# A change to a kernel

A Trainium2 kernel in raw Bass. Each change is traced through the code before it is run; then its result is given, and at the end why.

## The inputs

From the reference program:

~~~python
kernel_name = 'mk_perceiver_d2_seqx_r8_3d9806'
~~~

The reference program's inputs, by name, type and shape:

~~~text
x: float32 [32, 32, 128]
ctx_1024: float32 [32, 257, 128]
L0_attn_Wk: float32 [128, 128]
L0_attn_Wv: float32 [128, 128]
L0_attn_Wr: float32 [128, 128]
L0_attn_Wo: float32 [128, 128]
L0_attn_time_decay: float32 [128]
L0_attn_time_first: float32 [128]
L0_attn_time_mix_key: float32 [128]
L0_attn_time_mix_value: float32 [128]
L0_attn_time_mix_receptance: float32 [128]
L0_ffn_shared_up: float32 [512, 128]
L0_ffn_shared_gate: float32 [512, 128]
L0_ffn_shared_down: float32 [128, 512]
L0_ffn_routed_up: float32 [7, 512, 128]
L0_ffn_routed_gate: float32 [7, 512, 128]
L0_ffn_routed_down: float32 [7, 128, 512]
L0_ffn_router_w: float32 [7, 128]
L1_xattn_w1: float32 [128, 512]
L1_xattn_b1: float32 [512]
L1_xattn_w2: float32 [512, 128]
L1_xattn_b2: float32 [128]
L1_xattn_g1: float32 [128]
L1_xattn_beta1: float32 [128]
L1_xattn_g2: float32 [128]
L1_xattn_beta2: float32 [128]
L1_xattn_g3: float32 [128]
L1_xattn_beta3: float32 [128]
L1_attn_Wq: float32 [128, 128]
L1_attn_bq: float32 [128]
L1_attn_Wk: float32 [128, 128]
L1_attn_bk: float32 [128]
L1_attn_Wv: float32 [128, 128]
L1_attn_bv: float32 [128]
L1_attn_Wo: float32 [128, 128]
L1_attn_bo: float32 [128]
L1_attn_Whel: float32 [16, 64, 8]
L1_attn_bhel: float32 [16, 64]
L1_ffn_gate: float32 [128, 16]
L1_ffn_W1: float32 [16, 128, 256]
L1_ffn_b1: float32 [16, 256]
L1_ffn_W2: float32 [16, 256, 128]
L1_ffn_b2: float32 [16, 128]
~~~

## The kernel

This version passes the check below. Parts that the changes do not touch are left out, as marked.

~~~python
import math
from contextlib import ExitStack
import concourse.bass as bass
from concourse import mybir
F32 = mybir.dt.float32
F32R = mybir.dt.float32r
BF16 = mybir.dt.bfloat16
I32 = mybir.dt.int32
ALU = mybir.AluOpType
ACT = mybir.ActivationFunctionType
AX = mybir.AxisListType
P = 128
NSEQ, T, D = 32, 32, 128
NT = NSEQ * T // P
HT = NT // 2
HN = HT * P
SPT = P // T
SPH = SPT * HT
S = 257
EPS = 1e-5
NE0, FF0, TOP0 = 8, 512, 2
NE1, FF1, TOP1 = 16, 256, 3
FFD = 512
NH, HD, HP = 16, 8, 32
# ... lines 25 to 28 left out
VECS = [("tmk", 1), ("tmv", 1), ("tmr", 1), ("td", 1), ("tf", 1), ("db1", FFD // P), ("bqE", 2), ("bkE", 2), ("bqD", 4), ("bkD", 4),
        ("b1m", NE1 * FF1 // P)]
MATS = [("Wk", D), ("Wv", D), ("Wr", D), ("Wo", D), ("router", NE0 - 1), ("dw1", FFD), ("dw2", FFD),
# ... lines 32 to 36 left out
def offsets(table):
    at, out = 0, {}
# ... lines 39 to 42 left out
VEC_AT, VEC_W = offsets(VECS)
MAT_AT, MAT_W = offsets(MATS)
ROW_AT, ROW_W = offsets(ROWS)
CON_AT, CON_W = offsets(CONSTS)
def build(nc, d):
    with ExitStack() as ctx:
        def sb(name, shape, dt=F32):
            return ctx.enter_context(nc.sbuf_tensor(name, shape, dt))
        def sem(name):
            return ctx.enter_context(nc.semaphore(name))
        turn = [ctx.enter_context(nc.psum_tensor(f"turn{k}", [P, 512], F32)) for k in range(2)]
        pair = [ctx.enter_context(nc.psum_tensor(f"pair{k}", [P, 2, 512], F32)) for k in range(3)]
        bank = [turn[k][:, :] for k in range(2)] + [pair[k][:, j, :] for k in range(3) for j in range(2)]
        vec = sb("vec", [P, VEC_W])
        mat = sb("mat", [P, MAT_W])
# ... lines 58 to 65 left out
        Y = sb("Y", [P, NT, D])
        Y2b = sb("Y2b", [P, NT * D + 8])
        Y2 = Y2b[:, 0:NT * D].rearrange("p (t h) -> p t h", t=NT)
        YT = sb("YT", [P, NT * P])
        st = sb("st", [P, NT, 6])
        mv = sb("mv", [P, NT, 2])
        ve, ry, rt = sb("ve", [P, NT]), sb("ry", [P, NT]), sb("rt", [P, NT])
# ... lines 73 to 78 stand in the diff
        arena_r = sb("arena_r", [P, NSEQ * (S + 2 * D)], F32R)
        zT = arena[:, 0:NSEQ * S].rearrange("p (b s) -> p b s", s=S)
        z = arena[:, NSEQ * S:NSEQ * (S + 2 * D)].rearrange("p (b c h) -> p b c h", c=2, h=D)
        zkey = sb("zkey", [P, NT, D])
        pkey = sb("pkey", [P, NT])
        work = sb("work", [P, 18 * HN + 8])
        W0C, W1C = 3 * FF0, 2 * 2 * FF1
# ... lines 86 to 90 left out
        wraw = sb("wraw", [P, W0C])
        wh = [sb(f"wh{k}", [P, W0C], F32R) for k in range(2)]
        wl = [sb(f"wl{k}", [P, W0C], F32R) for k in range(2)]
        xch = [sb(f"xch{k}", [P, HN], F32R) for k in range(2)]
        xcl = [sb(f"xcl{k}", [P, HN], F32R) for k in range(2)]
        ph = [sb(f"ph{k}", [P, HN], F32R) for k in range(2)]
        pl = [sb(f"pl{k}", [P, HN], F32R) for k in range(2)]
        def slot(k, n=1):
            return work[:, k * HN:(k + n) * HN]
        def vcol(name, k=0, n=1):
            return vec[:, VEC_AT[name][0] + k:VEC_AT[name][0] + k + n]
        def mcol(name, k=0, n=None):
            a, w = MAT_AT[name]
            return mat[:, a + k:a + k + (w if n is None else n)]
        def rcol(name):
            return row[:, ROW_AT[name][0]:ROW_AT[name][0] + D]
        def ccol(name):
            return con[:, CON_AT[name][0]:CON_AT[name][0] + CON_AT[name][1]]
        def half(buf, h):
            return buf[:, h * HT:(h + 1) * HT, :].rearrange("p t h -> p (t h)")
        def yt(h):
            return YT[:, h * HN:(h + 1) * HN]
        def blk(ap, i):
            return ap[:, i * P:(i + 1) * P]
        ident = ccol("ident")
# ... lines 116 to 125 left out
        mix_w = lambda s, g: work[:, 13 * HN + (3 * s + g) * D:13 * HN + (3 * s + g + 1) * D]
        act_out = [slot(1), slot(2)]
        moe_copy = lambda h: slot(5 + h)
        g3f = work[0:3 * NE1, 7 * HN:9 * HN]
        sprob, spT, smask = (lambda h: slot(11 + h)), (lambda h: slot(13 + h)), (lambda h: slot(15 + h))
        hid = lambda h: slot(4 * h, 4)
# ... lines 132 to 140 stand in the diff
        oT = lambda h: slot(16)
        hsum, hm = (lambda u: hstat[:, 16 * (u % 2):16 * (u % 2) + 16]), hstat[:, 32:48]
# ... lines 143 to 160 stand in the diff
        zT_loaded, z_loaded = ([sem(f"{n}_loaded{t}") for t in range(NT)] for n in ("zT", "z"))
        rw_loaded = sem("rw_loaded")
        dve_step, act_step, pool_step = sem("dve_step"), sem("act_step"), sem("pool_step")
        const_ready = sem("const_ready")
        eps_ready, n_var, n_inv = sem("eps_ready"), sem("n_var"), sem("n_inv")
        tok_ready = sem("tok_ready")
        tr_done = sem("tr_done")
        feat_ready = sem("feat_ready")
        y_hi, y_lo, y_lo2 = sem("y_hi"), sem("y_lo"), sem("y_lo2")
        c_scores, c_max, c_probs, c_key, c_ptr, c_pT, c_out, c_x = (
            sem("c_" + n) for n in ("scores", "max", "probs", "key", "ptr", "pT", "out", "x"))
        k_turned, k_seq, k_spread, k_key = (sem("k_" + n) for n in ("turned", "seq", "spread", "key"))
        r_decay = sem("r_decay")
        r_omt, r_w, r_kvr, r_er, r_arg, r_relu, r_exp, r_rw, r_out = (
            sem("r_" + n) for n in ("omt", "w", "kvr", "er", "arg", "relu", "exp", "rw", "out"))
        m_logits, m_shift, m_exp, m_parts, m_gT, m_g3, m_gf = (
            sem("m_" + n) for n in ("logits", "shift", "exp", "parts", "gT", "g3", "gf"))
        LOGITS, MIXED_OUT = [bank[0], bank[6]], [bank[2], bank[6]]
# ... lines 179 to 187 stand in the diff
            "wload", "whi", "wsplit", "gbc", "xcm", "xch", "xcp", "gate", "mm", "act", "mul", "hi", "prod", "down",
            "copied", "back", "x")} for k in range(2)]
        stored = sem("stored")
# ... lines 191 to 201 left out
        WC = FF0
        WCH0, WCH1 = W0C // WC, W1C // WC
# ... lines 204 to 215 left out
        def _(sp):
            xv = d["x"].rearrange("(t p) h -> p t h", p=P)
            sp.dma_start(X[:, :, :], xv).then_inc(x_loaded, 16)
            sp.dma_start(con[:, :], d["con"]).then_inc(con_loaded, 16)
            sp.dma_start(zlast[:, :], d["zlast"].rearrange("s t h -> s (t h)")).then_inc(zl_loaded, 16)
            for t in range(NT):
                sp.dma_start(zT[:, SPT * t:SPT * t + SPT, :], d["zT"][t]).then_inc(zT_loaded[t], 16)
                sp.dma_start(z[:, SPT * t:SPT * t + SPT, :, :], d["z"][t]).then_inc(z_loaded[t], 16)
            sp.dma_start(vec[:, :], d["vec"]).then_inc(rw_loaded, 16)
# ... lines 225 to 238 stand in the diff
                with sp.Fori(1, n) as e:
                    sp.wait_ge(m["wsplit"], (WCH0, WCH1)[k] * e)
                    sp.dma_start(wraw[:, 0:cols], w[bass.ds(e, 1), :, :].rearrange("e p n -> p (e n)"))\
                        .then_inc(m["wload"], 16)
            ov = d["out"].rearrange("(t p) h -> p t h", p=P)
            for h in range(2):
                sp.wait_ge(moe[1]["x"], h + 1)
                sp.dma_start(ov[:, h * HT:(h + 1) * HT, :], X[:, h * HT:(h + 1) * HT, :]).then_inc(stored, 16)
            sp.wait_ge(stored, 32)
        @block.tensor
        def _(pe):
            turns = [0]
            def turn4(src):
                n = turns[0]
                turns[0] += 1
                pe.wait_ge(tok_ready, n + 1)
                if n >= 2:
                    pe.wait_ge(feat_ready, n - 1)
                for i in range(HT):
                    last = pe.transpose(blk(bank[n % 2], i), src(i), ident)
                last.then_inc(tr_done, 1)
                return n + 1
            def mm3(out, ah, al, bh, bl, start, stop):
                pe.matmul(out, ah, bh, start=start, stop=False)
                pe.matmul(out, ah, bl, start=False, stop=False)
                return pe.matmul(out, al, bh, start=False, stop=stop)
# ... lines 265 to 324 left out
            def moe0():
# ... lines 326 to 333 left out
                def gate(i, q):
                    k, h, f = STEPS0[q % len(STEPS0)]
                    pe.wait_ge(m["act"], len(STEPS0) * i + q + FREE0["act"])
                    a, cols = slice(f * P, (f + 1) * P), slice(h * HN, (h + 1) * HN)
# ... lines 338 to 343 left out
                def shared_value(q):
                    cols = slice(STEPS0[q][1] * HN, (STEPS0[q][1] + 1) * HN)
# ... lines 346 to 395 left out
            def moe1():
# ... lines 397 to 405 left out
                def up(i, q):
                    k, h, f = STEPS1[q % len(STEPS1)]
                    base = len(STEPS1) * i
                    cols = slice(h * HN, (h + 1) * HN)
# ... lines 410 to 515 left out
            for h in range(2):
# ... lines 517 to 519 left out
                for f in range(FFD // P):
# ... lines 521 to 525 left out
                    pe.matmul(bank[2 + u % 2], blk(mcol("dw1"), f), yt(h), start=True, stop=True).then_inc(f_h, 1)
                pe.wait_ge(f_relu, (h + 1) * (FFD // P))
                pe.wait_ge(c_pT, 2 * NT)
                for i in range(HT):
                    for f in range(FFD // P):
# ... lines 531 to 577 stand in the diff
                    pe.wait_ge(h_norm, 4 * u + 4)
                    pe.wait_ge(h_dq, u + 1)
                    pe.wait_ge(h_dk, u + 1)
                if 2 * u + p == 0:
                    pe.wait_ge(h_vb, HT)
                if 2 * u + p >= 1:
                    pe.wait_ge(h_sxa, 2 * u + p)
                    pe.wait_ge(h_sxd, 2 * u + p)
# ... lines 586 to 600 stand in the diff
                    pe.wait_ge(feat_ready, 17)
                for i in range(HT):
                    last = pe.transpose(blk(bank[0], i), blk(ex(u), i), ident)
                last.then_inc(h_et, 1)
            def weigh_values(u):
# ... lines 606 to 616 stand in the diff
                    last = pe.matmul(blk(bank[1], i), blk(ets(u), i), blk(vb(h * HT + i), g), start=True, stop=True)
                last.then_inc(h_pv, 1)
            def values(t, b):
                by_slot = mcol("WvT").rearrange("p (g s x) -> p s g x", g=4, s=4)
                for s in range(4):
                    for j in range(SPT):
                        c = (t * SPT + j) * T
                        last = pe.matmul(b[32 * s:32 * s + 32, 32 * j:32 * j + 32], YT[:, c:c + T], by_slot[:, s],
                                         start=True, stop=True)
                last.then_inc(h_v, 1)
            def turn_results(h):
                if h == 0:
                    pe.wait_ge(h_ets, 5)
                turn4(lambda i: Y[:, h * HT + i, :])
            def project_out(h):
                if h == 0:
                    pe.wait_ge(h_o, 5)
                pe.wait_ge(feat_ready, 17 + h)
                for i in range(HT):
# ... lines 636 to 687 stand in the diff
                if h == 1:
                    pe.wait_ge(h_x, 2)
                n = turn4(lambda i: Y[:, h * HT + i, :])
                pe.wait_ge(feat_ready, n)
# ... lines 692 to 694 left out
        def _(act):
            count = {"turn": 0, "step": 0, "norm": 0}
            def step(ins):
                count["step"] += 1
                ins.then_inc(act_step, 1)
                act.wait_ge(act_step, count["step"])
            def copy_turned(dst):
                n = count["turn"]
                count["turn"] += 1
                act.wait_ge(tr_done, n + 1)
                act.activation(dst, bank[n % 2], ACT.Copy).then_inc(feat_ready, 1)
# ... lines 706 to 715 left out
            def weights_hi(m, load, k, c, free):
# ... lines 717 to 719 left out
                cols = slice(c * WC, (c + 1) * WC)
                act.activation(wh[k][:, cols], wraw[:, cols], ACT.Copy).then_inc(m["whi"], 1)
            scale = float(D) ** -0.5
# ... lines 723 to 810 left out
            for h in range(2):
                act.wait_ge(a_masked, h + 1)
                for i in range(HT):
                    t = h * HT + i
                    last = act.activation(blk(sprob(h), i), blk(smask(h), i), ACT.Exp, bias=nmx[:, t:t + 1],
                                          scale=scale, accum_out=ssum[:, t:t + 1])
# ... lines 817 to 830 left out
            for h in range(2):
                copy_turned(yt(h))
                act.wait_ge(c_key, 2 * NT)
                for f in range(FFD // P):
                    u = h * (FFD // P) + f
                    act.wait_ge(f_h, u + 1)
                    act.activation(hid(h)[:, f * HN:(f + 1) * HN], bank[2 + u % 2], ACT.Relu,
                                   bias=vcol("db1", f)).then_inc(f_relu, 1)
                    if f == 0:
                        inverse_std(1 - h)
            def squares(m):
                if m >= 2:
                    act.wait_ge(h_n2, m - 1)
                for j in range(2):
                    n = 2 * m + j
                    act.wait_ge(h_hel, n + 1)
                    act.activation(sq(m)[:, j * HN:(j + 1) * HN], bank[2 + n % 4], ACT.Square).then_inc(h_sq, 1)
            def inverse(m):
                act.wait_ge(h_n2, m + 1)
                step(act.activation(n2(m), n2(m), ACT.Ln, scale=float(2 ** 20), bias=lntiny[:, :]))
                act.activation(n2(m), n2(m), ACT.Exp, scale=-0.5, bias=(cq, ck)[m % 2][:, :]).then_inc(h_inv, 1)
            def extract(u, p):
                act.wait_ge(h_s, 2 * u + p + 1)
                if u >= 2:
                    act.wait_ge(h_exp, u - 1)
                for j in (2, 3):
# ... lines 857 to 894 stand in the diff
                        act.wait_ge(h_pv, u - 3)
                    act.activation(ets(u - 2), bank[0], ACT.Copy).then_inc(h_ets, 1)
                if u < len(HEL):
# ... lines 898 to 913 stand in the diff
            round_turned(0)
            m = moe[1]
            act.sem_inc(m["act"], FREE1["act"])
            inverse_std(1)
            copy_turned(yt(1))
# ... lines 919 to 921 left out
            def relu(i, q):
# ... lines 923 to 928 left out
                at = 4 * NF1 * i + (VEC_AT["b1m"][0] + q // (2 * NF1) * NF1 + f)
# ... lines 930 to 949 left out
        def _(pool):
            pool.memset(zerob[:, :], 0.0)
            pool.memset(cq[:, :], LN2 * 10 + math.log(QF))
# ... lines 953 to 958 stand in the diff
            pool.tensor_copy(selb[:, :], con[:, CON_AT["sel0"][0]:CON_AT["sel1"][0] + CON_AT["sel1"][1]])\
                .then_inc(pool_step, 1)
            pool.wait_ge(pool_step, 1)
            pool.memset(omt[:, :], 1.0).then_inc(r_omt, 1)
# ... lines 963 to 969 stand in the diff
                c = slice(h * HN, (h + 1) * HN)
                pool.tensor_tensor(yTl[:, c], YT[:, c], yTh[:, c].bitcast(F32), ALU.subtract).then_inc(y_lo, 1)
            def weights_lo(m, nch, load, k):
                for c in range(nch):
                    cols = slice(c * WC, (c + 1) * WC)
                    pool.wait_ge(m["whi"], nch * load + c + 1)
                    pool.tensor_tensor(wl[k][:, cols], wraw[:, cols], wh[k][:, cols].bitcast(F32), ALU.subtract)\
                        .then_inc(m["wsplit"], 1)
            def pool_body0(i, last):
                weights_lo(moe[0], WCH0, 2 * i + 1, 1)
                if not last:
                    weights_lo(moe[0], WCH0, 2 * i + 2, 0)
            weights_lo(moe[0], WCH0, 0, 0)
            y_rest(0, 1)
# ... lines 984 to 1005 stand in the diff
                    pool.wait_ge(h_norm, 2 * m - 2)
                s4 = sq(m).rearrange("p (j c m) -> p j c m", j=2, c=2)
                pool.tensor_tensor(n2(m).rearrange("p (j m) -> p j m", j=2), s4[:, :, 0], s4[:, :, 1], ALU.add)\
                    .then_inc(h_n2, 1)
            def pair_hi(src, k, c):
                cols = slice(c * WC, (c + 1) * WC)
                own_wait(pool)
                pool.tensor_copy(wh[1 - k][:, cols], src[:, cols]).then_inc(moe[1]["whi"], 1)
            def pair_lo(src, load, k, c):
                cols = slice(c * WC, (c + 1) * WC)
                pool.wait_ge(moe[1]["whi"], WCH1 * load + c + 1)
# ... lines 1017 to 1025 stand in the diff
                    pair_hi(first_pair, 0, m - 7)
                if m in (9, 10):
                    pair_lo(first_pair, 0, 0, m - 9)
            def split_pair(load, k, free):
                pool.wait_ge(moe[1]["wload"], 16 * load + 16)
                pool.wait_ge(moe[1]["down"], free)
# ... lines 1032 to 1043 left out
        def _(dve):
            count = {"step": 0, "norm": 0}
            def step(ins):
                count["step"] += 1
                ins.then_inc(dve_step, 1)
                dve.wait_ge(dve_step, count["step"])
# ... lines 1050 to 1152 left out
            def routing_parts(w, call, meanwhile=None):
# ... lines 1154 to 1162 left out
                for h in range(2):
                    dve.wait_ge(m_gT, 2 * call + h + 1)
                    src = GATES_T[call][h][0:3 * w, 0:HN]
                    c = slice(h * HN, (h + 1) * HN)
                    dve.tensor_copy(g3b[0:3 * w, c], src).then_inc(m_g3, 1)
            def add_experts(m, h):
                dve.wait_ge(m["back"], h + 1)
# ... lines 1170 to 1175 stand in the diff
                if t == 5:
                    dve.wait_ge(c_x, HT)
                    var[0] = statistics((0,), X)
                if t == NT:
                    normal((0,), X, Y, var[0])
# ... lines 1181 to 1306 left out
            def other_norms(t):
                if t == 0:
                    norm1(1, var[1])
                if t == 6:
                    dve.wait_ge(c_x, NT + HT)
# ... lines 1312 to 1333 stand in the diff
                return statistics((h,), Y2)
            def decoder_end(h, n):
# ... lines 1336 to 1360 stand in the diff
                    dve.wait_ge(h_exp, u - 1)
                for j in (0, 1):
                    rows = slice(T * j, T * j + T)
                    last = dve.tensor_copy(own_scores(u, p, rows), own_banks(rows))
                last.then_inc(h_sxd, 1)
            def normalise(m):
                dve.wait_ge(h_inv, m + 1)
                if m >= 4:
                    dve.wait_ge(h_s, 2 * (m // 2) - 2)
                for j in range(2):
                    n = 2 * m + j
                    inv = n2(m)[:, j * 256:(j + 1) * 256].rearrange("p (b s) -> p b s", s=T // 2)
# ... lines 1373 to 1377 left out
            def value_blocks(t, b):
                dve.wait_ge(h_v, HT if t < HT else t // 2 * 2 + 2)
                keep = ccol("slot4").rearrange("p (a s x) -> p a s x", a=1, s=4).to_broadcast([P, 4, 4, HD])
                for j in range(SPT):
                    v = b[:, 32 * j:32 * j + 32].rearrange("p (g a x) -> p g a x", g=4, a=1).to_broadcast([P, 4, 4, HD])
                    last = dve.tensor_tensor(vb(t).rearrange("p (g b s x) -> p b g s x", g=4, b=4, s=4)[:, j], v, keep,
                                             ALU.mult)
                last.then_inc(h_vb, 1)
            def softmax_shift(u):
                dve.wait_ge(h_sxd, 2 * u + 2)
                dve.wait_ge(h_sxa, 2 * u + 2)
                s3 = sx(u).rearrange("p (g t) -> p g t", t=T)
                step(dve.tensor_reduce(hm, s3, AX.X, ALU.max))
                top = hm.rearrange("p (g a) -> p g a", a=1).to_broadcast([P, NH, T])
                dve.tensor_tensor(s3, s3, top, ALU.subtract).then_inc(h_sub, 1)
# ... lines 1393 to 1397 left out
            def result(u):
# ... lines 1399 to 1401 left out
                for j in range(SPT):
                    rows = slice(T * j, T * j + T)
                    inv = hsum(u)[rows, :].rearrange("p (i s a) -> p i s a", i=4, a=1).to_broadcast([T, HT, 4, HD])
# ... lines 1405 to 1407 left out
                last.then_inc(h_o, 1)
                if g == 3:
                    dve.wait_ge(h_o, u + 1)
                    v = Y[:, h * HT:(h + 1) * HT, :]
                    dve.tensor_tensor(v, v, along("bv"), ALU.add).then_inc(tok_ready, 1)
                    xv = X[:, h * HT:(h + 1) * HT, :]
                    step(dve.tensor_tensor(xv, xv, along("bo"), ALU.add))
# ... lines 1415 to 1457 stand in the diff
            dve.sem_inc(m["mul"], FREE1["mul"])
            dve.sem_inc(m["prod"], FREE1["prod"])
            dve.wait_ge(h_x, 2)
            layernorm((1,), X, Y)
# ... lines 1462 to 1486 left out
def kernel(**inputs):
# ... lines 1488 to 1499 left out
    def strips(m):
# ... lines 1501 to 1506 left out
    whel = np.zeros((2, 8, HD, NH // 2, 2, 2, 2, HP), f32)
    bhel = np.zeros((2, 2, HP, NH // 2, 2), f32)
    for u in range(NH // 2):
        for j in range(2):
            hd = 2 * u + j
# ... lines 1512 to 1515 left out
    whel = whel.reshape(P, -1)
    bhel = bhel.reshape(P, -1)
    hbias = np.zeros((34, 3 * FF0), f32)
# ... lines 1519 to 1526 left out
            "bqD": strips(a["L1_attn_bq"][:, None]).reshape(4, P).T, "bkD": strips(a["L1_attn_bk"][:, None]).reshape(4, P).T,
# ... lines 1528 to 1532 left out
            "WkD": strips(a["L1_attn_Wk"]), "gate": a["L1_ffn_gate"]}
    rows = {"g1": a["L1_xattn_g1"], "be1": a["L1_xattn_beta1"], "g2": a["L1_xattn_g2"], "be2": a["L1_xattn_beta2"],
# ... lines 1535 to 1580 left out
~~~

## The check

Each version is built for the chip and then run in the instruction-level simulator with its race detector on. The run must end, and the outputs must be finite and agree with the reference within bounds. A version can fail by a data race, a semaphore race, a deadlock, NaN or inf, wrong values, a read of memory that it has not written, or a refusal by the build. The simulator fills memory that was never written with NaN and refuses most reads of bytes that still belong to an earlier tile.

## Change 1, to the kernel above

~~~diff
--- before.py
+++ after.py
@@ -73,6 +73,7 @@
         nmx, ssum = sb("nmx", [P, NT]), sb("ssum", [P, NT])
         omt, tdn, step_bias = sb("omt", [P, 3]), sb("tdn", [P, 1]), sb("step_bias", [P, 2])
         hstat, lntiny = sb("hstat", [P, 48]), sb("lntiny", [P, 1])
+        hc = sb("hc", [P, 24])
         eps = sb("eps", [P, 1])
         with nc.sbuf_tensor("arena", [P, NSEQ * (S + 2 * D)], F32) as arena:
             pass
@@ -132,9 +133,14 @@
         HEL = [(u // 4, u % 4) for u in range(8)]
         aslot = lambda k: arena[:, k * HN:(k + 1) * HN]
         rot = lambda n: aslot(n % 8)
-        dot_q, dot_k = (lambda u: aslot(8 + u % 2)), (lambda u, k: aslot(10 + 2 * k + u % 2))
+        dot_q, dot_k = (lambda u: aslot(8 + u % 3)), (lambda u: aslot(11 + u % 3))
         rslot = lambda k: arena_r[:, k * HN:(k + 1) * HN]
-        qe_h, qe_l = (lambda h, w: rslot(22 + 4 * h + 2 * w)), (lambda h, w: rslot(23 + 4 * h + 2 * w))
+        stack = lambda u, w: rslot(22 + 2 * w + u % 2)
+        by_parity = lambda v: v.rearrange("p (m c) -> p c m", c=2)
+        two_rows = lambda v: v.rearrange("p (c m) -> p c m", c=2)
+        q_bias, k_bias = (lambda g: hc[:, g:g + 1]), (lambda g: hc[:, 4 + g:5 + g])
+        q_bias_lo, k_bias_lo = (lambda g: hc[:, 8 + g:9 + g]), (lambda g: hc[:, 12 + g:13 + g])
+        m_first, m_second, m_third, m_bias = (hc[:, 16 + i:17 + i] for i in range(4))
         sq = lambda m: slot(4 + 2 * (m % 2), 2)
         n2 = lambda m: slot(8 + m % 2)
         sx, ex, ets = (lambda u: slot(10 + u % 2)), (lambda u: slot(12 + u % 2)), (lambda u: slot(14 + u % 2))
@@ -143,18 +149,16 @@
         vb_at = [Y2b[:, 0:HN], wraw[:, 0:HN], arena[:, 30 * HN:31 * HN], arena[:, 31 * HN:32 * HN],
                  Y2b[:, HN:2 * HN], wraw[:, HN:2 * HN], wraw[:, 2 * HN:3 * HN], slot(17)]
         vb = lambda t: vb_at[t]
-        bias_at, ones = [ph[0], ph[1], pl[0]], pl[1]
-        def hel_bias(k):
-            r, c = (0, k) if k < 12 else (32, k - 12)
-            return blk(bias_at[c // 4], c % 4), ones[:, 8 * r:8 * r + 256]
         def own_banks(rows):
             return pair[2][rows, :, :].rearrange("p j (i k t) -> p j i k t", i=2, k=2)[:, :, :, :, rows]
         def own_scores(u, p, rows):
             return sx(u)[rows, :].rearrange("p (i j k t) -> p j i k t", i=4, j=2, k=2)[:, :, 2 * p:2 * p + 2]
-        def whel(parts, k):
-            c = k * P if k < 12 else W1C + (k - 12) * P
-            return parts[k // 12][:, c:c + P]
-        first_pair = arena[:, 14 * HN:16 * HN]
+        HEL_HI = 11
+        def whel(b, par):
+            buf, b = (wh[0], b) if b < HEL_HI else (wl[0], b - HEL_HI)
+            at = b * P + T * (1 - par)
+            return buf[:, at:at + P]
+        first_pair = arena[:, 26 * HN:28 * HN]
         def parts_of(w):
             return gpart[:, 0:NT * 3 * w].rearrange("p (t n) -> p t n", t=NT)
         x_loaded, con_loaded, par_loaded, zl_loaded = sem("x_loaded"), sem("con_loaded"), sem("par_loaded"), sem("zl_loaded")
@@ -179,9 +183,9 @@
         GATES_T = [[b.bitcast(BF16) for b in two] for two in (bank[6:8], bank[0:2])]
         a_scores, a_masked, a_out, a_y2 = (sem("a_" + n) for n in ("scores", "masked", "out", "y2"))
         f_h, f_relu, f_out, f_sum = (sem("f_" + n) for n in ("h", "relu", "out", "sum"))
-        h_w, bias_loaded, h_bias, bias_zero = sem("h_w"), sem("bias_loaded"), sem("h_bias"), sem("bias_zero")
-        h_e, h_eh, h_ec, h_hel, h_sq, h_n2, h_inv, h_norm, h_d, h_dq, h_dk, h_v, h_vb = (
-            sem("h_" + n) for n in ("e", "eh", "ec", "hel", "sq", "n2", "inv", "norm", "d", "dq", "dk", "v", "vb"))
+        h_w, h_zero, h_mask, strips_loaded, qk_loaded = (sem(n) for n in ("h_w", "h_zero", "h_mask", "strips_loaded", "qk_loaded"))
+        h_hel, h_sq, h_n2, h_inv, h_norm, h_d, h_dq, h_hk, h_qs, h_dk, h_v, h_vb = (
+            sem("h_" + n) for n in ("hel", "sq", "n2", "inv", "norm", "d", "dq", "hk", "qs", "dk", "v", "vb"))
         h_s, h_sxa, h_sxd, h_sub, h_exp, h_sum, h_et, h_ets, h_pv, h_o, h_out, h_x = (
             sem("h_" + n) for n in ("s", "sxa", "sxd", "sub", "exp", "sum", "et", "ets", "pv", "o", "out", "x"))
         moe = [{n: sem(f"moe{k}_{n}") for n in (
@@ -225,14 +229,36 @@
             n = MAT_AT["dw1"][0]
             sp.dma_start(mat[:, 0:n], d["mat"][:, 0:n]).then_inc(rw_loaded, 16)
             sp.dma_start(wraw[:, :], d["w0"][0]).then_inc(moe[0]["wload"], 16)
-            sp.dma_start(mat[:, n:MAT_W], d["mat"][:, n:MAT_W]).then_inc(par_loaded, 16)
+            a, w = MAT_AT["Whel"]
+            sp.dma_start(mat[:, n:a], d["mat"][:, n:a]).then_inc(par_loaded, 16)
+            sp.dma_start(mat[:, a + w:MAT_W], d["mat"][:, a + w:MAT_W]).then_inc(par_loaded, 16)
             sp.dma_start(row[:, :], d["row"].to_broadcast([P, ROW_W])).then_inc(par_loaded, 16)
             sp.dma_start(mb2[:, :], d["mb2"]).then_inc(par_loaded, 16)
+            sp.wait_ge(h_zero, 1)
+            blocks = lambda v: v.rearrange("p (b x) -> p b x", x=P)
+            raw, bias = blocks(d["mat"][:, a:a + w]), blocks(d["hbias"])
+            for s in range(4):
+                for rep in range(3):
+                    r = T * s + HD * rep
+                    sp.dma_start(hc[r:r + HD, 0:8], d["vec"][T * s:T * s + HD, VEC_AT["bqD"][0]:VEC_AT["bqD"][0] + 8])\
+                        .then_inc(qk_loaded, 16)
+            for s in range(4):
+                j, k = s // 2, s % 2
+                for g in range(4):
+                    pr = 2 * g + k
+                    hd = 2 * pr + j
+                    to = slice(64 * j + T, 64 * j + 2 * T)
+                    for rep in range(3):
+                        r = T * s + HD * rep
+                        sp.dma_start(blocks(mat[r:r + HD, a:a + w])[:, 2 * pr:2 * pr + 2, to],
+                                     raw[hd % 8 * HD:hd % 8 * HD + HD, 2 * pr:2 * pr + 2, 64 * j:64 * j + T])\
+                            .then_inc(strips_loaded, 16)
+                    r, b = (0, 2 * pr) if pr < 6 else (32, 2 * pr - 12)
+                    sp.dma_start(blocks(mat[T * s + 24:T * s + 26, a:a + w])[:, 2 * pr:2 * pr + 2, to],
+                                 bias[r:r + 2, b:b + 2, 64 * j:64 * j + T]).then_inc(strips_loaded, 16)
             for k, (w, cols, n) in enumerate(((d["w0"], W0C, NE0), (d["w1"], W1C, NE1 // 2))):
                 m = moe[k]
                 if k == 1:
-                    sp.wait_ge(moe[0]["wsplit"], NE0 * WCH0)
-                    sp.dma_start(wraw[0:34, :], d["hbias"]).then_inc(bias_loaded, 16)
                     sp.wait_ge(c_x, 2 * NT)
                     sp.dma_start(first_pair, w[0]).then_inc(m["wload"], 16)
                     sp.wait_ge(h_pv, len(HEL))
@@ -531,47 +557,38 @@
                         last = pe.matmul(blk(bank[4 + h], i), blk(hid(h), f * HT + i), blk(mcol("dw2"), f),
                                          start=f == 0, stop=f == FFD // P - 1)
                 last.then_inc(f_out, 1)
-            def project(h, w, b):
-                parity = yt(h).rearrange("p (m c) -> p c m", c=2)
-                for g in range(2):
-                    for c in range(2):
-                        last = pe.matmul(b[64 * c:64 * c + 64, g * 256:(g + 1) * 256],
-                                         mcol(("WqE", "WkE")[w], g * 64, 64), parity[:, c, :], start=True, stop=True)
-                last.then_inc(h_e, 1)
             def dots(u, w):
                 h, g = HEL[u]
                 cols = slice(h * HN, (h + 1) * HN)
-                if u >= 1:
-                    pe.wait_ge((h_dq, h_dk)[w], u)
+                if g == 0 and w == 0:
+                    pe.wait_ge(y_lo, 2 + h)
                 if w == 0:
-                    if u >= 3:
-                        pe.wait_ge(h_ets, u - 2)
-                    if u in (3, 4):
-                        pe.wait_ge(h_ec, u)
-                    if u >= 5:
-                        pe.wait_ge(h_vb, min(HT + 2 * (u - 4), NT))
-                    if u == 7:
-                        pe.wait_ge(feat_ready, 17)
+                    if u >= 1:
+                        pe.wait_ge(h_dq, u)
+                    if u >= 4:
+                        pe.wait_ge(h_ets, u - 3)
+                    if u >= 6:
+                        pe.wait_ge(h_vb, HT + 2 * (u - 5))
                 else:
-                    if u >= 3:
-                        pe.wait_ge(h_o, u - 2)
-                    if u == 7:
-                        pe.wait_ge(h_x, 1)
+                    if u >= 1:
+                        pe.wait_ge(h_dk, u)
+                    if u == 3:
+                        pe.wait_ge(feat_ready, 16)
+                    if u >= 4:
+                        pe.wait_ge(h_o, u - 3)
                 mm3(bank[w], blk(xch[w], g), blk(xcl[w], g), yTh[:, cols], yTl[:, cols], True, True).then_inc(h_d, 1)
             def rotate(u, w, j):
-                h, g = HEL[u]
-                n, pr = 4 * u + 2 * w + j, 2 * g + j
+                n = 4 * u + 2 * w + j
+                if j == 0:
+                    pe.wait_ge((h_qs, h_dk)[w], u + 1)
                 if n == 3:
                     pe.wait_ge(f_sum, 2)
                 if n >= 4:
                     pe.wait_ge(h_norm, n - 3)
-                cols = slice((pr // 4) * 256, (pr // 4 + 1) * 256)
                 for c in range(2):
-                    bias, one = hel_bias(2 * pr + c)
-                    o = bank[2 + n % 4][:, c * 256:(c + 1) * 256]
-                    pe.matmul(o, bias, one, start=True, stop=False)
-                    last = mm3(o, whel(wh, 2 * pr + c), whel(wl, 2 * pr + c), qe_h(h, w)[:, cols], qe_l(h, w)[:, cols],
-                               False, True)
+                    for par in range(2):
+                        last = pe.matmul(bank[2 + n % 4][:, c * 256:(c + 1) * 256], whel(4 * (u % 4) + 2 * j + c, par),
+                                         stack(u, w)[:, par * 256:(par + 1) * 256], start=par == 0, stop=par == 1)
                 last.then_inc(h_hel, 1)
             def score(u, p):
                 if p == 0:
@@ -586,15 +603,20 @@
                 for i in range(2):
                     cols = slice((2 * p + i) * P, (2 * p + i + 1) * P)
                     for k in range(2):
-                        for n, (a, b) in enumerate(((rot(4 * u + k), rot(4 * u + 2 + k)), (dot_q(u), dot_k(u, k)))):
-                            for j in range(2):
-                                rows = slice(64 * j, 64 * j + 64)
-                                last = pe.matmul(pair[2][:, j, (2 * i + k) * P:(2 * i + k + 1) * P], a[rows, cols],
-                                                 b[rows, cols], start=n == 0, stop=n == 1, skip_group_check=True)
+                        for j in range(2):
+                            o = pair[2][:, j, (2 * i + k) * P:(2 * i + k + 1) * P]
+                            rows = slice(64 * j, 64 * j + 64)
+                            pe.matmul(o, rot(4 * u + k)[rows, cols], rot(4 * u + 2 + k)[rows, cols],
+                                      start=True, stop=False, skip_group_check=True)
+                        for j in range(2):
+                            o = pair[2][:, j, (2 * i + k) * P:(2 * i + k + 1) * P]
+                            rows = slice(64 * j + T * k, 64 * j + T * k + T)
+                            last = pe.matmul(o, dot_q(u)[rows, cols], dot_k(u)[rows, cols],
+                                             start=False, stop=True, skip_group_check=True)
                 last.then_inc(h_s, 1)
             def turn_weights(u):
                 pe.wait_ge(h_exp, u + 1)
-                pe.wait_ge(h_dq, min(u + 3, 8))
+                pe.wait_ge(h_dq, min(u + 4, 8))
                 if u >= 1:
                     pe.wait_ge(h_ets, u)
                 if u == 5:
@@ -606,11 +628,9 @@
                 h, g = HEL[u]
                 pe.wait_ge(h_ets, u + 1)
                 pe.wait_ge(h_vb, HT * (h + 1))
-                pe.wait_ge(h_dk, min(u + 3, 8))
+                pe.wait_ge(h_dk, min(u + 4, 8))
                 if u >= 1:
                     pe.wait_ge(h_o, u)
-                if u == 0:
-                    pe.wait_ge(feat_ready, 16)
                 if u == 5:
                     pe.wait_ge(h_x, 1)
                 for i in range(HT):
@@ -636,52 +656,40 @@
                     last = pe.matmul(blk(bank[1], i), blk(oT(h), i), mcol("WoT"), start=True, stop=True)
                 last.then_inc(h_out, 1)
             n = turn4(lambda i: Y[:, i, :])
+            pe.wait_ge(h_w, 1)
+            for w in range(2):
+                dots(0, w)
             pe.wait_ge(feat_ready, n)
-            for w in range(2):
-                project(0, w, bank[6 + w])
-            pe.wait_ge(h_w, 1)
-            pe.wait_ge(h_bias, 1)
+            for t in range(HT):
+                values(t, blk(bank[6], t))
             for u in range(len(HEL) + 2):
-                if u % 4 == 0 and u < len(HEL):
-                    pe.wait_ge(y_lo, 2 + u // 4)
-                    pe.wait_ge(h_ec, 2 + u // 2)
                 if u < len(HEL):
                     for w in range(2):
-                        dots(u, w)
-                    for w in range(2):
-                        if u == 2 and w == 1:
-                            pe.wait_ge(h_dk, 3)
-                            turn4(lambda i: Y[:, HT + i, :])
                         for j in range(2):
                             rotate(u, w, j)
-                if u == 0:
-                    for t in range(HT):
-                        values(t, blk(bank[6], t))
-                if u >= 2 and u != 8:
+                if u + 1 < len(HEL):
+                    for w in range(2):
+                        dots(u + 1, w)
+                if u == 7:
+                    project_out(0)
+                if 1 <= u <= len(HEL):
+                    score(u - 1, 0)
+                if u >= 2:
                     turn_weights(u - 2)
                 if 1 <= u <= len(HEL):
-                    score(u - 1, 0)
-                if u == 8:
-                    turn_weights(6)
-                    score(7, 1)
-                if 2 <= u <= 5:
-                    pe.wait_ge(h_dq, u + 1)
+                    score(u - 1, 1)
+                if u == 1:
+                    pe.wait_ge(h_dk, 3)
+                    turn4(lambda i: Y[:, HT + i, :])
+                if u in (4, 5):
+                    pe.wait_ge(h_dq, u + 2)
                     pe.wait_ge(h_ets, u - 1)
-                    if u == 2:
-                        pe.wait_ge(feat_ready, 16)
-                    if u <= 3:
-                        project(1, u - 2, bank[0])
-                    else:
-                        for t in (2 * (u - 4), 2 * (u - 4) + 1):
-                            values(HT + t, blk(bank[0], t))
+                    for t in (2 * (u - 4), 2 * (u - 4) + 1):
+                        values(HT + t, blk(bank[0], t))
                 if u == 6:
                     turn_results(0)
                 if u >= 2:
                     weigh_values(u - 2)
-                if 1 <= u < len(HEL):
-                    score(u - 1, 1)
-                if u == 6:
-                    project_out(0)
             turn_results(1)
             project_out(1)
             for h in range(2):
@@ -857,38 +865,39 @@
                     rows = slice(T * j, T * j + T)
                     last = act.activation(own_scores(u, p, rows), own_banks(rows), ACT.Copy)
                 last.then_inc(h_sxa, 1)
-            def project(h, w, b):
-                act.wait_ge(h_e, 2 * h + w + 1)
-                for g in range(2):
-                    c = slice(g * 256, (g + 1) * 256)
-                    last = act.activation(qe_h(h, w)[:, c], b[:, c], ACT.Identity, bias=vcol(("bqE", "bkE")[w], g))
-                last.then_inc(h_eh, 1)
+            def prep(u):
+                g = u % 4
+                act.wait_ge(h_d, 2 * u + 1)
+                if u >= 3:
+                    act.wait_ge(h_s, 2 * u - 4)
+                act.activation(dot_q(u), bank[0], ACT.Identity, bias=q_bias(g))
+                act.activation(two_rows(stack(u, 0)), by_parity(bank[0]), ACT.Identity, bias=q_bias_lo(g), scale=m_second)\
+                    .then_inc(h_dq, 1)
+                act.wait_ge(h_d, 2 * u + 2)
+                act.activation(two_rows(stack(u, 1)), by_parity(bank[1]), ACT.Identity, bias=k_bias_lo(g), scale=m_second)\
+                    .then_inc(h_hk, 1)
             inverse_std(0)
             copy_turned(yt(0))
-            for w in range(2):
-                project(0, w, bank[6 + w])
             round_turned(0)
+            act.wait_ge(h_w, 1)
+            prep(0)
             inverse_std(1)
             for u in range(len(HEL) + 2):
                 if u < len(HEL):
-                    act.wait_ge(h_d, 2 * u + 1)
-                    if u >= 2:
-                        act.wait_ge(h_s, 2 * u - 2)
-                    act.activation(dot_q(u), bank[0], ACT.Identity, bias=vcol("bqD", u % 4)).then_inc(h_dq, 1)
+                    squares(2 * u)
+                    squares(2 * u + 1)
                 if u >= 2:
                     act.wait_ge(h_sub, u - 1)
                     if u >= 4:
                         act.wait_ge(h_et, u - 3)
                         act.wait_ge(h_sum, u - 3)
                     act.activation(ex(u - 2), sx(u - 2), ACT.Exp, scale=0.5 * float(HD) ** -0.5).then_inc(h_exp, 1)
+                if u + 1 < len(HEL):
+                    prep(u + 1)
                 if u < len(HEL):
-                    squares(2 * u)
-                    if u == 2:
-                        copy_turned(yt(1))
-                    squares(2 * u + 1)
                     inverse(2 * u)
-                if u == 8:
-                    extract(7, 0)
+                if 1 <= u <= len(HEL):
+                    extract(u - 1, 0)
                 if u >= 2:
                     act.wait_ge(h_et, u - 1)
                     if u >= 4:
@@ -898,16 +907,13 @@
                     inverse(2 * u + 1)
                 if u == 0:
                     inverse_std(1)
-                if u == 2:
+                if 1 <= u <= len(HEL):
+                    extract(u - 1, 1)
+                if u == 1:
+                    copy_turned(yt(1))
                     round_turned(1)
-                if 1 <= u < len(HEL):
-                    extract(u - 1, 0)
-                if u in (2, 3):
-                    project(1, u - 2, bank[0])
                 if u == 6:
                     copy_turned(oT(0))
-                if 1 <= u <= len(HEL):
-                    extract(u - 1, 1)
             inverse_std(0)
             copy_turned(oT(1))
             copy_turned(yt(0))
@@ -953,6 +959,8 @@
             pool.memset(lntiny[:, :], 1e-26)
             pool.memset(eps[:, :], EPS).then_inc(eps_ready, 1)
             pool.memset(ck[:, :], LN2 * 10)
+            pool.memset(hc[:, :], 0.0)
+            pool.memset(mcol("Whel"), 0.0).then_inc(h_zero, 1)
             pool.wait_ge(con_loaded, 16)
             pool.tensor_copy(identb[:, :], ident)
             pool.memset(g3b[:, :], 0.0)
@@ -963,7 +971,7 @@
             pool.wait_ge(rw_loaded, 32)
             pool.wait_ge(r_omt, 1)
             pool.tensor_tensor(omt[:, :], omt[:, :], vcol("tmk", 0, 3), ALU.subtract).then_inc(r_omt, 1)
-            pool.wait_ge(par_loaded, 3 * 16)
+            pool.wait_ge(par_loaded, 4 * 16)
             pool.sem_inc(const_ready, 1)
             def y_rest(h, n):
                 pool.wait_ge(y_hi, n)
@@ -984,22 +992,34 @@
             bodies(pool, NE0 // 2, pool_body0)
             pool.wait_ge(moe[0]["down"], SUMMED[0][1])
             pool.wait_ge(tok_ready, 8)
-            for b in bias_at:
-                pool.memset(b[:, :].bitcast(F32), 0.0)
-            pool.memset(ones[:, :].bitcast(F32), 0.0).then_inc(pool_step, 1)
-            pool.wait_ge(pool_step, 2)
-            for r in (0, 32):
-                pool.memset(ones[r:r + 2, 8 * r:8 * r + 256].bitcast(F32), 1.0).then_inc(bias_zero, 1)
-            pool.wait_ge(bias_zero, 2)
-            parts = [(wh[0][:, :], wl[0][:, :], mcol("Whel", 0, W0C)),
-                     (wh[1][:, W1C:W1C + HN], wl[1][:, W1C:W1C + HN], mcol("Whel", W0C, HN)),
-                     (xch[0][:, :], xcl[0][:, :], mcol("WqD")), (xch[1][:, :], xcl[1][:, :], mcol("WkD"))]
-            for hi, lo, w in parts:
+            pool.memset(wl[0][:, 5 * P:5 * P + T].bitcast(F32), 0.0)
+            a = MAT_AT["WqD"][0]
+            qk = mat[:, a:a + 8 * P].rearrange("p (s x) -> p s x", x=T)
+            for rep in (1, 2):
+                pool.tensor_copy(qk[:, :, HD * rep:HD * rep + HD], qk[:, :, 0:HD]).then_inc(pool_step, 1)
+            pool.wait_ge(qk_loaded, 12 * 16)
+            pool.wait_ge(h_mask, 4)
+            pool.tensor_scalar(hc[:, 0:8], hc[:, 0:8], m_bias, None, ALU.add).then_inc(pool_step, 1)
+            pool.wait_ge(strips_loaded, 64 * 16)
+            whole = HEL_HI * P + T
+            parts = [(wh[0][:, 0:whole], mcol("Whel", 0, whole)), (wl[0][:, 0:5 * P], mcol("Whel", HEL_HI * P, 5 * P))]
+            for w, raw in parts:
+                pool.tensor_scalar(w, raw, m_third, None, ALU.mult).then_inc(pool_step, 1)
+            pool.wait_ge(pool_step, 4)
+            pool.tensor_scalar(hc[:, 8:16], hc[:, 0:8], m_second, None, ALU.mult)
+            strips = [(xch[0][:, :], xcl[0][:, :], mcol("WqD")), (xch[1][:, :], xcl[1][:, :], mcol("WkD"))]
+            for hi, lo, w in strips:
                 pool.tensor_copy(hi, w).then_inc(pool_step, 1)
-            pool.wait_ge(pool_step, 6)
-            for hi, lo, w in parts:
+            pool.wait_ge(pool_step, 8)
+            for w, raw in parts:
+                pool.tensor_tensor(w, raw, w.bitcast(F32), ALU.subtract)
+            for hi, lo, w in strips:
                 last = pool.tensor_tensor(lo, w, hi.bitcast(F32), ALU.subtract)
             last.then_inc(h_w, 1)
+            def stack_q(u):
+                pool.wait_ge(h_dq, u + 1)
+                s = two_rows(stack(u, 0))
+                pool.tensor_tensor(s, by_parity(dot_q(u)), s.bitcast(F32), ALU.subtract).then_inc(h_qs, 1)
             def add_squares(m):
                 pool.wait_ge(h_sq, 2 * m + 2)
                 if m >= 2:
@@ -1017,9 +1037,12 @@
                 pool.tensor_tensor(wl[1 - k][:, cols], src[:, cols], wh[1 - k][:, cols].bitcast(F32), ALU.subtract)\
                     .then_inc(moe[1]["wsplit"], 1)
             y_rest(0, 3)
+            stack_q(0)
             for m in range(2 * len(HEL)):
                 add_squares(m)
-                if m == 6:
+                if m % 2 == 1 and m // 2 + 1 < len(HEL):
+                    stack_q(m // 2 + 1)
+                if m == 3:
                     y_rest(1, 4)
                 if m in (7, 8):
                     pool.wait_ge(moe[1]["wload"], 16)
@@ -1170,6 +1193,13 @@
                 dve.tensor_tensor(half(X, h), BACK[h], half(X, h), ALU.add).then_inc(m["x"], 1)
             dve.wait_ge(x_loaded, 16)
             layernorm((0, 1), X, Y)
+            in_strip = ident.rearrange("p (s x) -> p s x", x=T)
+            for m, (a, b) in zip((m_first, m_second, m_third, m_bias), ((0, 8), (8, 16), (16, 24), (24, T))):
+                dve.wait_ge(h_zero, 1)
+                step(dve.tensor_reduce(m, in_strip[:, :, a:b], AX.XY, ALU.add))
+            dve.tensor_reduce(hc[:, 20:21], in_strip[:, :, 25:26], AX.XY, ALU.add).then_inc(h_mask, 3)
+            dve.wait_ge(h_mask, 3)
+            dve.tensor_tensor(m_third, m_third, hc[:, 20:21], ALU.add).then_inc(h_mask, 1)
             dve.wait_ge(k_key, 2)
             var = [0, 0]
             def first_half(t):
@@ -1312,22 +1342,11 @@
                     norm2(0, statistics((0,), Y2))
             cross(1, other_norms)
             norm2(1, statistics((1,), Y2))
-            def stage_bias():
-                dve.wait_ge(bias_loaded, 16)
-                dve.wait_ge(bias_zero, 2)
-                for c, b in enumerate(bias_at):
-                    raw = wraw[0:34, c * HN:(c + 1) * HN]
-                    step(dve.tensor_copy(b[0:34, :], raw))
-                    last = dve.scalar_tensor_tensor(b[0:34, :], b[0:34, :].bitcast(F32), ccol("biaslo")[0:34, :], raw,
-                                                    ALU.mult, ALU.add)
-                last.then_inc(h_bias, 1)
             def decoder_sum(h):
                 dve.wait_ge(tok_ready, 13 + h)
                 dve.wait_ge(tr_done, 13 + h)
                 v = Y2[:, h * HT:(h + 1) * HT, :]
                 step(dve.tensor_tensor(v, v, along("b2"), ALU.add))
-                if h == 0:
-                    stage_bias()
                 dve.wait_ge(f_out, h + 1)
                 dve.tensor_tensor(half(Y2, h), bank[4 + h], half(Y2, h), ALU.add).then_inc(f_sum, 1)
                 dve.wait_ge(f_sum, h + 1)
@@ -1336,25 +1355,19 @@
                 normal((h,), Y2, Y2, n, lambda h: step(affine(h, Y2, "g3", "be3")))
                 step(dve.tensor_tensor(half(X, h), half(Y2, h), half(X, h), ALU.add))
                 return statistics((h,), X)
-            def split_qk(h, w, b):
-                dve.wait_ge(h_eh, 2 * h + w + 1)
-                for g in range(2):
-                    c = slice(g * 256, (g + 1) * 256)
-                    last = dve.scalar_tensor_tensor(qe_l(h, w)[:, c], b[:, c], vcol(("bqE", "bkE")[w], g),
-                                                    qe_h(h, w)[:, c].bitcast(F32), ALU.add, ALU.subtract)
-                last.then_inc(h_ec, 1)
             normal((0,), X, Y, decoder_end(0, decoder_sum(0)))
             var[1] = decoder_sum(1)
-            for w in range(2):
-                split_qk(0, w, bank[6 + w])
             var[1] = decoder_end(1, var[1])
             def mask_dot(u):
                 dve.wait_ge(h_d, 2 * u + 2)
-                if u >= 2:
-                    dve.wait_ge(h_s, 2 * u - 2)
-                bias = vcol("bkD", u % 4)
-                dve.tensor_scalar(dot_k(u, 0), bank[1], bias, ccol("maskA"), ALU.add, ALU.mult)
-                dve.tensor_scalar(dot_k(u, 1), bank[1], bias, ccol("maskB"), ALU.add, ALU.mult).then_inc(h_dk, 1)
+                if u >= 3:
+                    dve.wait_ge(h_s, 2 * u - 4)
+                dve.tensor_scalar(dot_k(u), bank[1], k_bias(u % 4), m_first, ALU.add, ALU.mult)
+            def stack_k(u):
+                dve.wait_ge(h_hk, u + 1)
+                s = two_rows(stack(u, 1))
+                dve.scalar_tensor_tensor(s, by_parity(bank[1]), k_bias(u % 4), s.bitcast(F32), ALU.add, ALU.subtract)\
+                    .then_inc(h_dk, 1)
             def extract(u, p):
                 dve.wait_ge(h_s, 2 * u + p + 1)
                 if u >= 2:
@@ -1415,43 +1428,39 @@
             def add_out(h):
                 dve.wait_ge(h_out, h + 1)
                 dve.tensor_tensor(half(X, h), bank[1], half(X, h), ALU.add).then_inc(h_x, 1)
-            dve.wait_ge(h_bias, 1)
+            dve.wait_ge(h_w, 1)
+            mask_dot(0)
+            stack_k(0)
+            for t in range(HT):
+                value_blocks(t, blk(bank[6], t))
             for u in range(len(HEL) + 2):
-                if u < len(HEL):
-                    mask_dot(u)
+                if u + 1 < len(HEL):
+                    mask_dot(u + 1)
                 if u == 8:
                     extract(7, 0)
                 if u >= 2:
                     softmax_sum(u - 2)
+                if 1 <= u < len(HEL):
+                    extract(u - 1, 0)
+                if u == 7:
+                    add_out(0)
+                if u + 1 < len(HEL):
+                    stack_k(u + 1)
                 if u == 9:
                     var[0] = statistics((0,), X)
                 if u < len(HEL):
                     normalise(2 * u)
-                if 1 <= u < len(HEL):
-                    extract(u - 1, 0)
-                if u < len(HEL):
                     normalise(2 * u + 1)
                 if u == 0:
-                    for t in range(HT):
-                        value_blocks(t, blk(bank[6], t))
-                if u == 1:
                     normal((1,), X, Y, var[1])
-                if u in (2, 3):
-                    split_qk(1, u - 2, bank[0])
                 if u in (4, 5):
                     for t in (2 * (u - 4), 2 * (u - 4) + 1):
                         value_blocks(HT + t, blk(bank[0], t))
-                if u == 8:
-                    extract(7, 1)
-                    softmax_shift(7)
+                if 1 <= u <= len(HEL):
+                    extract(u - 1, 1)
+                    softmax_shift(u - 1)
                 if u >= 2:
                     result(u - 2)
-                if 1 <= u < len(HEL):
-                    extract(u - 1, 1)
-                if u == 6:
-                    add_out(0)
-                if 1 <= u < len(HEL):
-                    softmax_shift(u - 1)
             normal((0,), X, Y, var[0])
             add_out(1)
             m = moe[1]
~~~

### Trace

1. Hunks in order.
- New tile `hc` [128, 24]: biases in columns 0-15, masks in 16-19, scratch in 20.
- `dot_q`/`dot_k` move to arena slots 8-10 and 11-13. `stack` takes `arena_r` slots 22-25, `first_pair` slots 26-27. `whel` reads `wh[0]` (11 blocks) and `wl[0]` (5 blocks).
- Semaphores added: `h_zero`, `h_mask`, `strips_loaded`, `qk_loaded`, `h_hk`, `h_qs`. Removed: `bias_loaded`, `h_bias`, `bias_zero`, `h_e`, `h_eh`, `h_ec`.
- SP: the `mat` load skips Whel; 12 DMAs go into `hc` and 64 into the Whel columns of `mat`.
- PE: `project` is removed; `dots`, `rotate`, `score` and the loop order are rewritten.
- ACT: `prep(u)` reads bank[0] and bank[1].
- Pool: memsets, weight preparation, `stack_q`.
- DVE: mask reductions, `mask_dot`, `stack_k`, loop order.

2. Load counts.
- `par_loaded` gets 4 DMAs = 64, matching `4 * 16`.
- `qk_loaded` gets 4×3 = 12 DMAs, matching `12 * 16`.
- `strips_loaded` gets 4×4×(3+1) = 64 DMAs, matching `64 * 16`.
- The destinations are disjoint: rows 32s+8rep..+8 and 32s+24..+26, blocks 2pr..2pr+1. For s=0, pr runs 0,2,4,6; for s=3 it runs 1,3,5,7.
- `sp.wait_ge(h_zero, 1)` places all of them behind the Whel memset.
- `pool.memset(hc...)` carries no increment of its own and precedes that memset. The Trainium skill, "GPSIMD Engine Reference", says each Q7 core starts the next instruction after finishing its own share, so per partition the hc memset comes first.

3. Operand legality.
- The Pool lines that the change adds touch only `mat`, `hc`, `wh`, `wl`, `xch`, `xcl` and the arenas, never PSUM. `stack_k` has one PSUM tensor input.
- `whel` width: W0C = 1536 and `whole` = 11·128+32 = 1440. For b=10, par=0, `at` = 1312 and the read ends at 1440.
- For b=15, par=0, `at` = 4·128+32 = 544 and the read ends at 672. Columns 640..672 are written by `pool.memset(wl[0][:, 5 * P:5 * P + T]...)`.
- The arena holds 32·513 = 16416 columns, and slot 27 ends at 14336.
- The second matmul group in `score` starts at partitions 0, 32, 64 and 96 with 32 rows, all multiples of 32.
- The builder accepts a memset through `.bitcast(F32)` into an F32R tile: the version before the change does it on `ph` and `pl`, and passes.

4. Masks on DVE.
- Four stepped reductions write `hc` columns 16-19.
- The fifth writes column 20 with `.then_inc(h_mask, 3)`. `dve.wait_ge(h_mask, 3)` follows, then the add increments by 1. Pool waits for 4, which only the full sequence reaches.
- The reductions read `ident` from `con`. The printed DVE waits before them are `x_loaded` and `h_zero`. Pool raises `h_zero` before `pool.wait_ge(con_loaded, 16)`, so `h_zero` says nothing about `con`.
- The body of `layernorm` is left out, so whether it waits on `const_ready` or `con_loaded` cannot be settled.

5. `pool_step` count, starting from 1.
- The two `qk` copies give 2 and 3, and the `hc` add gives 4.
- The two part multiplies give 5 and 6, and the two strip copies give 7 and 8.
- `pool.wait_ge(pool_step, 8)` needs all of them.
- `pool.wait_ge(pool_step, 4)` is issued after the increments to 5 and 6 are queued, with no wait between the five instructions. Can different increments meet the value 4? Each core handles its shares in order, and an instruction completes when all eight cores finish, so the fourth increment is the `hc` add. A checker that ignores this order could object, so this is a possible semaphore race.

6. First trip of the dots, bank[1].
- PE: `pe.wait_ge(h_w, 1)`, then `dots(0, 0)` writes bank[0] (h_d = 1) and `dots(0, 1)` writes bank[1] (h_d = 2).
- ACT `prep(0)`: `act.wait_ge(h_d, 2 * u + 2)` = 2, then `act.activation(two_rows(stack(u, 1)), by_parity(bank[1]), ...)` on all 128 partitions, incrementing `h_hk`.
- DVE `mask_dot(0)`: `dve.wait_ge(h_d, 2 * u + 2)` = 2, then `dve.tensor_scalar(dot_k(u), bank[1], ...)` on all 128 partitions.
- Does anything order these two reads? The DVE lines before it are `dve.wait_ge(h_w, 1)` and the h_d wait. The wait `dve.wait_ge(h_hk, u + 1)` stands in `stack_k`, after `mask_dot`.
- `mask_dot` no longer increments anything, and `prep` waits only on `h_d` and `h_s`. Both engines are released by the same increment, h_d = 2.
- The Trainium skill, "PSUM — Partial Sum Buffer", states that two engines on one bank and quadrant at once collide, and that this includes a ScalarE read against a VectorE read.
- In the version before the change, bank[1] after the dots was read by DVE alone and bank[0] by ACT alone. This ACT read of bank[1] is new.
- Finding: an unordered ACT read and DVE read of bank[1].

7. Later trips of the same pair.
- u=3: both sides wait for h_d ≥ 8 and h_s ≥ 2. `mask_dot(3)` opens DVE loop trip 2, and `stack_k(3)` with h_hk ≥ 4 comes later.
- ACT reaches `prep(3)` after `h_sub ≥ 1` from DVE trip 1, which precedes `mask_dot(3)` and so does not order the read behind it.
- u=7: h_d ≥ 16 and h_s ≥ 10, with the same shape. The pair is unordered on all eight trips.

8. Reuse of banks 0 and 1 by PE.
- `dots(u, 0)` waits h_dq ≥ u. `dots(u, 1)` waits h_dk ≥ u, raised by `stack_k(u-1)`, which waited on h_hk, so ACT's read is covered.
- `turn_weights(0)` in trip 2 waits h_dq ≥ 4, given by `prep(3)` in ACT trip 2.
- The `turn4` in trip 1 has n = 15 and writes bank[1] after `pe.wait_ge(h_dk, 3)`. `dots(3, 1)` then waits `feat_ready` 16, raised by `copy_turned(yt(1))`. These close.
- `dots(0, 0)` now runs before `pe.wait_ge(feat_ready, n)`, but it waits y_lo ≥ 2. That is `y_rest(0, 3)`, behind `round_turned(0)`, which follows ACT's `copy_turned(yt(0))`. The body of `round_turned` is left out.

9. `stack` slots.
- `prep(u+1)` overwrites the slot that `rotate(u-1)` read. It waits h_d ≥ 2u+3, and `dots(u+1)` is issued after `rotate(u)`. Matmuls complete in program order according to the Trainium skill, "TensorE: Matmul & The Clock Gate", so the slot is free.
- `rotate` waits `h_qs` or `h_dk` ≥ u+1 before reading.
- `values` writes bank[6] before `score(0, 0)`, which waits h_vb ≥ 4 at `2 * u + p == 0`.

10. Deadlock check.
- `stack_q(u+1)` follows `add_squares(2u+1)` and needs h_dq ≥ u+2. ACT runs both squares and then `prep(u+1)` without needing Pool's `stack_q(u+1)`.
- `prep(3)` needs h_s ≥ 2, from `score(0, 1)` in PE trip 1. That needs both extracts of (0, 0), which stand in trip 1 of ACT and DVE. No cycle appears in these trips.

11. Weighing. The counts, shapes and bank reuse close. The open points in steps 4 and 5 are possible only and depend on unseen lines or on the checker. The bank[1] pair of steps 6 and 7 lacks an ordering on every schedule and first arises at u=0. The forecast is a data race, reported as a PSUM bank conflict between `prep` and `mask_dot`.

Verdict before the run: it fails with a data race (chance of passing: 17 in 100).

### Result

The version failed with a data race.

~~~text
PsumBankConflict: PSUM bank conflict (core 0): Activation READ(turn1) and the earlier DVE READ(turn1) both use PSUM bank 1, partitions 0-31, and nothing orders them: the earlier instruction is DVE instruction #610 and engine Activation is only synchronized with DVE instructions through #593.
Prior Instruction I-5420 : DVE TensorScalarPtr wait:S[h_d]>=4 out=[dt.float32@arena_set+6144:[[16416, 128], [1, 512]]] in=[dt.float32@turn1_set:[[512, 128], [1, 512]], dt.float32@hc_set+5:[[24, 128], [1, 1]], dt.float32@hc_set+16:[[24, 128], [1, 1]]] op0=AluOpType.add reverse0=False op1=AluOpType.mult reverse1=False apply_transpose=False is_tensor_scalar_addr=False is_scalar_tensor_tensor=False is_tensor_tensor_scan=False negate_second_output=False 
Current Instruction I-3376 : ACT Activation wait:S[h_d]>=4 out=[dt.float32r@arena_r_set+12800:[[16416, 128], [1, 512]]] in=[dt.float32@turn1_set:[[512, 128], [1, 2], [2, 256]], dt.float32@hc_set+13:[[24, 128], [1, 1]], dt.float32@hc_set+17:[[24, 128], [1, 1]], 0] func=ActivationFunctionType.Identity  update:S[h_hk]++1
~~~

## Trying a fix

Steps 6 and 7 found it: `prep` and `mask_dot` both read bank[1]. The message is u=1: `h_d` ≥ 4 on both, DVE output arena column 6144 (slot 12), ACT output 12800 (slot 25). Moving the `h_hk` wait ahead of `mask_dot`'s read orders them on every trip.

~~~diff
--- before.py
+++ after.py
@@ -1361,9 +1361,9 @@
             def mask_dot(u):
                 dve.wait_ge(h_d, 2 * u + 2)
+                dve.wait_ge(h_hk, u + 1)
                 if u >= 3:
                     dve.wait_ge(h_s, 2 * u - 4)
                 dve.tensor_scalar(dot_k(u), bank[1], k_bias(u % 4), m_first, ALU.add, ALU.mult)
             def stack_k(u):
-                dve.wait_ge(h_hk, u + 1)
                 s = two_rows(stack(u, 1))
                 dve.scalar_tensor_tensor(s, by_parity(bank[1]), k_bias(u % 4), s.bitcast(F32), ALU.add, ALU.subtract)\
~~~

DVE now reads bank[1] only after ACT's read has completed, and the next ACT read there still waits through `h_dk` and PE. In trip u, `prep(u + 1)` needs `h_sub`, `h_norm` and `h_dk` only from earlier DVE trips, so the earlier wait closes no cycle. Remaining risks are faults hidden behind the first one: the `score` matmuls on 32 rows, later slot reuse, or the numbers. Passing is the likelier outcome. Chance of passing: 77 in 100.

The patched version failed with a data race.

~~~text
PsumBankConflict: PSUM bank conflict (core 0): PE WRITE(pair2) and the earlier PE WRITE(pair2) both use PSUM bank 6, partitions 0-31, and nothing orders them: the earlier instruction is PE instruction #1094 and engine PE is only synchronized with PE instructions through #1069. PSUM collision: two Tensor Engine matmuls from different row tiles (stationary operands at SBUF partitions 0 and 32, tiling mode 32x128) write the same PSUM bank quadrant (partitions 0-127 and 0-127) without ordering. The PE array runs different row tiles of one tiling mode concurrently; on trn2 this is NRT error 1004 (PSUM_COLLISION) at 4 or more fp32 columns per matmul and silently wrong sums at 1-2 columns. Order the two with a semaphore wait, or put them on different banks. (neuron-cc's scheduler fences such pairs, in a pass concourse does not run; Tile serializes the accesses to each PSUM bank.)
[cut]
~~~

### A second try, on top of the first

The bank[1] fault is gone; a second one that it hid now shows, in `score`. The change made the second matmul of each group use 32 rows from `64 * j + T * k`. For j=0 both k write bank 6, from row tiles 0 (k=0) and 32 (k=1), with no wait between; j=1 does the same in bank 7 from rows 64 and 96. Queue order does not order different row tiles of one tiling mode. The rest of the message is cut. Before the change both k used 64 rows from `64 * j`, one row tile per bank. A repair needs a completion between the k values: all k=0 matmuls go first, their last one raises a new `h_row`, and PE waits for it before k=1. One wait per call suffices, since the next call's `h_sxa` and `h_sxd` waits follow `h_s`.

~~~diff
--- before.py
+++ after.py
@@ -185,4 +185,5 @@
         f_h, f_relu, f_out, f_sum = (sem("f_" + n) for n in ("h", "relu", "out", "sum"))
         h_w, h_zero, h_mask, strips_loaded, qk_loaded = (sem(n) for n in ("h_w", "h_zero", "h_mask", "strips_loaded", "qk_loaded"))
+        h_row = sem("h_row")
         h_hel, h_sq, h_n2, h_inv, h_norm, h_d, h_dq, h_hk, h_qs, h_dk, h_v, h_vb = (
             sem("h_" + n) for n in ("hel", "sq", "n2", "inv", "norm", "d", "dq", "hk", "qs", "dk", "v", "vb"))
@@ -601,7 +602,10 @@
                     pe.wait_ge(h_sxa, 2 * u + p)
                     pe.wait_ge(h_sxd, 2 * u + p)
-                for i in range(2):
-                    cols = slice((2 * p + i) * P, (2 * p + i + 1) * P)
-                    for k in range(2):
+                for k in range(2):
+                    if k == 1:
+                        last.then_inc(h_row, 1)
+                        pe.wait_ge(h_row, 2 * u + p + 1)
+                    for i in range(2):
+                        cols = slice((2 * p + i) * P, (2 * p + i + 1) * P)
                         for j in range(2):
                             o = pair[2][:, j, (2 * i + k) * P:(2 * i + k + 1) * P]
~~~

Each `score` call raises `h_row` once, so the wait for `2 * u + p + 1` matches and depends only on PE work already issued. Matmuls complete in program order, so the last k=0 increment covers both banks. Each accumulation pair still finishes before the next start in its bank. Remaining risks are a checker that also objects to 64-row beside 32-row tiles, one more semaphore, and later faults or wrong values not yet reached. Chance of passing: 72 in 100.

The patched version passed the check.

The passing run covers both repairs in the simulator; the patched version was not run on a chip. Both cure. `mask_dot` loses its overlap with ACT's activation on `bank[1]`, which also leaves its `h_d` wait redundant. In each `score` call the k=1 matmuls now wait for the k=0 ones, while the 32-row operands stay. No run tested the `h_row` patch without the `h_hk` move. The second try's "A repair needs a completion between the k values" is too strict: the message also allows the two row tiles to write different banks.

## Why change 1 failed

Two engines may not access one PSUM bank and 32-partition quadrant at once, reads against reads included, by the page cited in step 6. Before the change DVE alone read the dot result in `bank[1]`, so the `h_d` wait sufficed.

The second fault has a rule on the same page: TensorE writes from different row tiles of one tiling mode may not share a bank and quadrant at once, and software has to keep them apart. Before the change each bank of `pair[2]` took its `score` matmuls from one 64-row tile.

The first fault can give an error and wrong data on a chip. Overlapping ScalarE and VectorE reads give `PSUM_COLLISION`, status 1004 and mostly wrong read data. Colliding row tiles give error 1004 at four or more fp32 columns per matmul. This kernel was not run on a chip.

The trace in hindsight. Step 6 decided the first fault, naming both reads of `bank[1]` and the misplaced `h_hk` wait.

The trip was placed wrongly. Step 11 says the conflict "first arises at u=0", and step 7 says "unordered on all eight trips". The message shows u = 1, with no report at u = 0. Likely a left-out line, such as an `n_inv` wait in `normal`, orders `mask_dot(0)` behind `prep(0)`: on DVE `decoder_end(1, var[1])` calls `normal` before `mask_dot(0)`, and on ACT `inverse_std(1)` follows `prep(0)`. Step 6 states its finding for the first trip, where it is then likely false, and its list of the DVE lines before the read leaves out that call.

The second fault was missed. Step 3 notes that the matmuls in `score` start at 0, 32, 64 and 96 and checks only that these are multiples of 32. It does not ask which of them share a bank, so step 11's "bank reuse close" is false.

Steps 4, 5 and 8 left doubts that rested on unseen lines or on the checker; the patched version ran to the end with no report on any of them. Step 5 is wrong to say "no wait between the five instructions": the waits on `qk_loaded`, `h_mask` and `strips_loaded` stand between them, and only a `pool_step` wait is absent.

To carry over. When a change gives a quadrant of a PSUM bank a second engine that reads or writes it, check on every trip that a chain of waits, direct or through other instructions and engines, puts one engine's access after the other's completion; a shared wait on the matmul's semaphore does not order the two. When a change narrows a matmul's rows, check which row tiles of one tiling mode now write one bank and quadrant, since queue order does not keep them apart.
